# A change to a kernel

A Trainium2 kernel in raw Bass. Each change is traced through the code before it is run; then its result is given, and at the end why.

## The inputs

From the reference program:

~~~python
kernel_name = 'mk_adaln_d2_jaxref_r8_2eeb36'
~~~

The reference program's inputs, by name, type and shape:

~~~text
L0_attn_x: float32 [16, 512, 128]
L0_attn_Wq: float32 [128, 512]
L0_attn_Wk: float32 [128, 512]
L0_attn_Wv: float32 [128, 512]
L0_attn_Wout: float32 [512, 128]
L0_attn_bout: float32 [128]
L0_ffn_w_gate: float32 [128, 8]
L0_ffn_w_expert: float32 [128, 128]
L0_ffn_b_expert: float32 [128]
L0_c: float32 [16, 128]
L0_wmod: float32 [128, 768]
L1_attn_Wq: float32 [128, 128]
L1_attn_Wk: float32 [128, 128]
L1_attn_Wv: float32 [128, 128]
L1_attn_bias_table: float32 [255, 16]
L1_attn_ln_gamma: float32 [128]
L1_attn_ln_beta: float32 [128]
L1_ffn_w_router: float32 [128, 8]
L1_ffn_w_gating: float32 [128, 8]
L1_ffn_w_gate: float32 [8, 128, 512]
L1_ffn_w_up: float32 [8, 128, 512]
L1_ffn_w_down: float32 [8, 512, 128]
L1_c: float32 [16, 128]
L1_wmod: float32 [128, 768]
~~~

## The kernel

This version passes the check below. Parts that the changes do not touch are left out, as marked.

~~~python
import numpy as np
import concourse.bass as bass
from concourse import mybir
from concourse.alu_op_type import AluOpType as ALU
from contextlib import ExitStack
F32 = mybir.dt.float32
F32R = mybir.dt.float32r
I32 = mybir.dt.int32
ACT = mybir.ActivationFunctionType
X = mybir.AxisListType.X
B, S, D = 16, 512, 128
P = 128
NC = S // P
EPS = 1e-5
H0, DH0 = 8, 64
PAIRS = H0 // 2
# ... lines 17 to 20 left out
G, HG = 4, 4
# ... lines 22 to 25 left out
FC = FF // P
TEMP = 0.1
NU = 3
NF = E1 * FC
def attention0_steps():
    steps = [("v0", 0), ("proj0", 0), ("v0", 1), ("proj0", 1)]
    steps += [("max0", 0, k) for k in range(4)] + [("mt0", 0)]
    for p in range(PAIRS):
        for jc in range(NC):
            steps.append(("sc0", p, jc))
            if p + 1 < PAIRS:
                steps.append(("max0", p + 1, jc))
            if jc:
                steps.append(("pv0", p, jc - 1))
        if p + 2 < PAIRS:
            steps.append(("proj0", p + 2))
        steps.append(("pv0", p, NC - 1))
        if p + 1 < PAIRS:
            steps.append(("mt0", p + 1))
        steps.append(("z0", p))
    return steps
def attention1_steps():
    steps = [("proj1", 0), ("v1",), ("tv",), ("proj1", 1)]
    steps += [("max1", 0, k) for k in range(8)] + [("mt1", 0)]
    for g in range(G):
        for jc in range(NC):
            steps += [("sc1", g, jc, 0), ("sc1", g, jc, 1)]
            if g + 1 < G:
                steps += [("max1", g + 1, 2 * jc), ("max1", g + 1, 2 * jc + 1)]
            if jc:
                steps.append(("pv1", g, jc - 1))
            if jc == 1 and g:
                steps.append(("nat", g - 1))
        if g + 2 < G:
            steps.append(("proj1", g + 2))
        steps.append(("pv1", g, NC - 1))
        if g + 1 < G:
# ... lines 63 to 71 stand in the diff
        if n < NF:
            steps.append(("gu", n))
# ... lines 74 to 81 stand in the diff
class Phase:
    def __init__(self, steps, a, f):
        self.steps, self.a, self.f = steps, a, f
        using = [s for s in steps if s[0] in UNITS]
        first = -len(using) % NU
        self.slot, self.before, last = {}, {}, [None] * NU
# ... lines 88 to 91 left out
class Signal:
    def __init__(self, sem, per):
        self.sem, self.per = sem, per
    def wait(self, eng, batch, n=0):
        assert -self.per <= n < self.per
        if isinstance(batch, int) and batch * self.per + n + 1 <= 0:
            return
        eng.wait_ge(self.sem, batch * self.per + (n + 1))
class Chain:
    def __init__(self, sem, per):
        self.sem, self.per, self.n = sem, per, 0
    def start(self):
        self.n = 0
    def link(self, ins):
        self.n += 1
        ins.then_inc(self.sem, 1)
    def wait(self, eng, batch):
        eng.wait_ge(self.sem, batch * self.per + self.n)
    def end(self):
        assert self.n == self.per, (self.sem, self.n)
def build_program(nc, x, cT, wmod, wqkv0, wout0, bout0, wg0, we0, be0, wqk1, wv1T, table, t_last,
                  gamma, beta, wr1, wgu1, wd1, out):
    ctx = ExitStack()
    with ctx:
        def sb(name, shape, dt=F32):
            return ctx.enter_context(nc.sbuf_tensor(name, shape, dt))
        def sem(name):
            return ctx.enter_context(nc.semaphore(name))
        def signal(name, per):
            return Signal(sem(name), per)
# ... lines 122 to 136 left out
        ident = sb("ident", [P, P])
# ... lines 138 to 141 left out
        neghalf = sb("neghalf", [P, NC])
        sT = sb("sT", [P, 2, B])
        modc = sb("modc", [P, 8, B])
        gam = sb("gam", [P, D])
        bet = sb("bet", [P, D])
# ... lines 147 to 152 stand in the diff
        ve = sb("ve", [P, NC])
        idle = sb("idle", [1, 2])
        rstd = sb("rstd", [P, NC])
        nrm = sb("nrm", [P, NC, D])
        h32 = sb("h32", [P, S])
        hT = sb("hT", [P, 2, S], F32R)
        gbo = sb("gbo", [P, D])
        xres = sb("xres", [P, NC, D])
# ... lines 161 to 163 left out
        PS = sb("PS", [P, 2, S])
        oT = sb("oT", [P, PAIRS, S])
# ... lines 166 to 177 left out
        g1 = sb("g1", [P, D])
        fT = sb("fT", [P, 2, S], F32R)
        xf = sb("xf", [P, NC, D])
        gbf = sb("gbf", [P, D])
        cw = sb("cw", [P, NC, E1])
        hs = sb("hs", [P, 4, S])
        acc = sb("acc", [P, NC, D])
        ws = sb("ws", [P, 2, 2, 2, FF // 2], F32R)
        V1 = V[:, :, :].rearrange("p c (h m) -> p c h m", h=H1)
        X1 = [qk[:, i, 0, 0, :] for i in range(2)]
        K1 = [qk[:, i, 2:4, :, :].rearrange("p a b n -> p (a b) n") for i in range(2)]
        OT = [oT[:, 0:2, :].rearrange("p a n -> p (a n)")[:, 0:S + 2 * P],
# ... lines 190 to 195 stand in the diff
        raw1 = stage[:, 2560:2816].rearrange("p (a b) -> p a b", a=2)
        rawt = stage[0:H1, 2816:3200]
        craw = stage[:, 3200:3200 + 2 * B].rearrange("p (a b) -> p a b", a=2)
        cth = stage[:, 3232:3232 + 2 * B].rearrange("p (a b) -> p a b", a=2)
        t0 = stage[0:H1, 3264:3265]
        tabx = nc.dram_tensor("tabx", (H1, 384), F32).ap()
# ... lines 202 to 208 left out
        s_ffn = sem("loaded_ffn")
        s_tab = sem("loaded_table")
        s_tabx = sem("table_spread")
        s_const = sem("constants")
        s_gconst = sem("pool_constants")
        s_sel = sem("selector_rows")
        s_th = sem("tanh_c")
        s_silu = sem("silu_c")
        s_pm = sem("mod_products")
        s_modc = sem("mod_columns")
# ... lines 219 to 225 stand in the diff
        mt0_ps = signal("mt0_ps", PAIRS)
        sc0_ps = signal("sc0_ps", NC * PAIRS)
        pv0_ps = signal("pv0_ps", NC * PAIRS)
        z0_ps = signal("z0_ps", PAIRS)
# ... lines 230 to 234 left out
        proj1_ps = signal("proj1_ps", G)
        max1_ps = signal("max1_ps", 8 * G)
        mt1_ps = signal("mt1_ps", G)
        sc1_ps = signal("sc1_ps", 2 * NC * G)
        pv1_ps = signal("pv1_ps", NC * G)
        d1_ps = signal("d1_ps", G)
        nat_ps = signal("nat_ps", G)
# ... lines 242 to 249 stand in the diff
        p0_up = signal("p0_up", NC * PAIRS)
        e0_up = signal("e0_up", 1)
        v1_up = signal("v1_up", 1)
        tv_up = signal("tv_up", 1)
        hi1_up = signal("hi1_up", 2 * G)
        m1_up = signal("m1_up", G)
        p1_up = signal("p1_up", 2 * NC * G)
        ot1_up = signal("ot1_up", 2 * G)
# ... lines 258 to 266 stand in the diff
        o0_up = signal("o0_up", PAIRS)
        ga0_up = signal("ga0_up", 1)
        d0_up = signal("d0_up", 1)
        cs_up = signal("cs_up", 1)
        kept_up = signal("kept_up", 1)
        y0_up = signal("y0_up", 1)
# ... lines 273 to 300 stand in the diff
        def freed_by(s):
            k = s[0]
# ... lines 303 to 309 stand in the diff
                return lo0_up, 4 * s[1] + 3, "a"
            if k == "max0":
                return max0_up, 4 * s[1] + s[2], "a"
            if k == "mt0":
# ... lines 314 to 316 left out
            if k == "z0":
                return rz0_up, s[1], "a"
            if k == "out0":
                return ga0_up, 0, "a"
            if k == "gate0":
# ... lines 322 to 326 left out
            if k == "tv":
                return tv_up, 0, "a"
            if k == "proj1":
                return lo1_up, 2 * s[1] + 1, "a"
            if k == "max1":
                return max1_up, 8 * s[1] + s[2], "a"
            if k == "mt1":
# ... lines 334 to 336 left out
            if k == "d1":
                return ot1_up, 2 * s[1] + 1, "a"
# ... lines 339 to 345 stand in the diff
        def run(eng, parts, chains=()):
            def walk(phase):
                for c in chains:
                    c.start()
                for s in phase.steps:
                    if s[0] in parts:
                        parts[s[0]](phase, *s[1:])
            walk(first)
            with eng.Fori(1, B) as t:
                walk(Phase(LOOP_STEPS, t, t - 1))
            walk(last)
        def unit(ph, *s):
            return ring[ph.slot[s]]
        def as32(ap):
            return ap.bitcast(F32)
        block = ctx.enter_context(nc.Block())
        @block.sync
        def _(sp):
            xv = x.rearrange("b (c p) d -> b p c d", p=P)
            ov = out.rearrange("b (c p) d -> b p c d", p=P)
            sp.dma_start(xin[:, :, :], xv[0]).then_inc(x_in.sem, 16)
            sp.dma_start(craw, cT).then_inc(s_mod, 16)
# ... lines 368 to 371 left out
            for k in range(2):
                sp.dma_start(wgate[:, :, k, :], wmod[:, :, 2 + 3 * k, :]).then_inc(s_mod, 16)
            sp.dma_start(raw0, wqkv0).then_inc(s_wq, 16)
            for dst, src in ((wo[:, :, :], wout0.rearrange("(a p) d -> p a d", p=P)),
# ... lines 376 to 380 left out
                sp.dma_start(dst, src).then_inc(s_small, 16)
            sp.dma_start(raw1, wqk1).then_inc(s_w1, 16)
            sp.wait_ge(s_tab, 1)
            sp.dma_start(rawt[:, P:P + TAB], table).then_inc(s_tabx, 16)
# ... lines 385 to 399 stand in the diff
                t, i = ph.a, p % 2
                for h in range(2):
                    r, o = (slice(0, 64), slice(64, 128)) if h == 0 else (slice(64, 128), slice(0, 64))
                    hi0_up.wait(sp, t, 4 * p + h)
                    sp.dma_start(as32(qk[0:64, i, 2, h, :]), as32(qk[r, i, 0, h, :])
                                 ).then_inc(dup0[i][h].sem, 16)
                    hi0_up.wait(sp, t, 4 * p + 2 + h)
                    sp.dma_start(as32(qk[o, i, 1, h, :]), as32(qk[r, i, 1, h, :])
                                 ).then_inc(dup0[i][h].sem, 16)
            def down(ph, n):
                if n == NF - 1:
# ... lines 411 to 417 stand in the diff
            pool.memset(upper[:, :], 1.0).then_inc(s_gconst, 1)
            pool.memset(mask[:, :], 1.0).then_inc(s_gconst, 1)
            pool.wait_ge(s_gconst, 3)
            pool.affine_select(out=ident[:, :], in_=ident[:, :], compare_op=ALU.not_equal, fill=1.0,
                               base=0, pattern=[[-1, P]], channel_multiplier=1).then_inc(s_gconst, 1)
            pool.affine_select(out=upper[:, :], in_=upper[:, :], compare_op=ALU.is_ge, fill=0.0,
                               base=0, pattern=[[1, P]], channel_multiplier=-1).then_inc(s_gconst, 1)
            for qd in range(3):
                for lo in (True, False):
                    mk = mask[QR * qd:QR * qd + QR, :]
                    pool.affine_select(out=mk, in_=mk, compare_op=ALU.is_ge, fill=0.0,
                                       base=0 if lo else DH1 - 1, pattern=[[-DH1 if lo else DH1, HG]],
                                       channel_multiplier=1 if lo else -1).then_inc(s_gconst, 1)
                    pool.wait_ge(s_gconst, 6 + 2 * qd + (not lo))
            pool.memset(neghalf[:, :], -0.5).then_inc(s_gconst, 1)
            for e in range(E0):
                pool.memset(rev[:, e:e + 1], float(E0 - e)).then_inc(s_gconst, 1)
            pool.memset(cs[:, 0, :], 0.0).then_inc(s_gconst, 1)
            pool.memset(rawt, 0.0).then_inc(s_tab, 1)
            def hold(chain, batch):
                if chain.n:
                    chain.wait(pool, batch)
                k = int(chain is hold_f)
                chain.link(pool.tensor_tensor(idle[0:1, k:k + 1], neghalf[0:1, 0:1], neghalf[0:1, 0:1],
                                              ALU.mult))
            def gates_step(ph):
# ... lines 444 to 450 stand in the diff
                                 .broadcast_to([96, 2, 2, S])).then_inc(sel_up.sem, 1)
                gates_ps.wait(pool, t, -1)
                hhi_up.wait(pool, t, -1)
                hold(hold_a, ph.a)
# ... lines 455 to 461 stand in the diff
                pool.tensor_tensor(gbo[:, :], gates[:, 0, :], bo[:, :], ALU.mult).then_inc(pool_a.sem, 1)
                pool_a.n += 1
                pool_a.wait(pool, t)
# ... lines 465 to 472 stand in the diff
                    return
                p0_up.wait(pool, t, NC * p + jc)
                if jc == 1:
                    if p:
                        z0_ps.wait(pool, t, p - 1)
                    pool.tensor_tensor(PS[:, :, :], Pt[:, 0, :, :], Pt[:, 1, :, :], ALU.add
                                       ).then_inc(ps0_up.sem, 1)
                else:
                    ps0_up.wait(pool, t, 3 * p + jc - 2)
                    pool.tensor_tensor(PS[:, :, :], PS[:, :, :], Pt[:, jc, :, :], ALU.add
                                       ).then_inc(ps0_up.sem, 1)
            def out0(ph):
# ... lines 485 to 487 left out
            def v1(ph):
                t = ph.a
                v1_up.wait(pool, t)
                pool.tensor_tensor(vt.rearrange("p c (h m) -> p c h m", h=H1), V1[:, :, :, 0:DH1],
                                   t254[:, :, :].unsqueeze(1).broadcast_to([P, NC, H1, DH1]),
                                   ALU.mult).then_inc(vt_up.sem, 1)
                pool.tensor_tensor(g1[:, :], gates[:, 2, :], gam[:, :], ALU.mult).then_inc(g1_up.sem, 1)
                pool.tensor_tensor(gbo[:, :], gates[:, 2, :], bet[:, :], ALU.mult).then_inc(pool_a.sem, 1)
                pool_a.n += 1
                pool_a.wait(pool, t)
                nrm_up.wait(pool, t, 2)
                pool.tensor_tensor(xres[:, :, :], xres[:, :, :],
                                   gbo[:, :].unsqueeze(1).broadcast_to([P, NC, D]), ALU.add
                                   ).then_inc(xb_up.sem, 1)
            def proj1(ph, g):
                t = ph.a
                lo1_up.wait(pool, t, 2 * g + 1)
                hold(hold_a, ph.a)
                for h in range(HG):
# ... lines 507 to 523 stand in the diff
                    e, q, i = m // 4, (m // 2) % 2, (m // 2) % 2
                    if m >= 4:
                        gu_ps.wait(pool, f, m - 3)
                        hold(hold_f, f)
                    src = wgu[:, e, :, q * 256:(q + 1) * 256]
                    pool.tensor_copy(ws[:, i, 0, :, :], src).then_inc(ws_up.sem, 1)
                    ws_up.wait(pool, f, m)
                    pool.tensor_tensor(ws[:, i, 1, :, :], src, as32(ws[:, i, 0, :, :]), ALU.subtract
                                       ).then_inc(ws_up.sem, 1)
            pool.wait_ge(s_gconst, 21)
            for i in range(2):
                pool.wait_ge(s_sel, i + 1)
# ... lines 536 to 543 stand in the diff
            act.wait_ge(s_mod, 80)
# ... lines 545 to 562 stand in the diff
            def proj0(ph, p):
                proj0_ps.wait(act, ph.a, p)
                u, i = unit(ph, "proj0", p), p % 2
# ... lines 566 to 569 left out
            def mt0(ph, p):
                mt0_ps.wait(act, ph.a, p)
                u = unit(ph, "mt0", p)
                act.activation(qk[64:66, p % 2, 2, :, :], u[0:2, 0, :].unsqueeze(1).broadcast_to([2, 2, S]),
                               COPY).then_inc(m0_up.sem, 1)
            def sc0(ph, p, jc):
# ... lines 576 to 580 left out
                act.activation(Pt[:, jc, :, :], unit(ph, "sc0", p, jc)[:, :, :], EXP,
                               scale=SCALE0).then_inc(p0_up.sem, 1)
            def gate0(ph):
                d0_up.wait(act, ph.a)
                act.activation(sm2[:, :, 0, :], sm[:, :, 0, :], EXP).then_inc(e0_up.sem, 1)
            def v1(ph):
# ... lines 587 to 590 left out
            def tv_step(ph):
                tv_ps.wait(act, ph.a)
                act.activation(tv[:, :], unit(ph, "tv")[:, 0, 0:D], COPY).then_inc(tv_up.sem, 1)
            def proj1(ph, g):
# ... lines 595 to 601 left out
            def mt1(ph, g):
                mt1_ps.wait(act, ph.a, g)
                act.activation(X1[g % 2][96:100, :], unit(ph, "mt1", g)[0:4, 0, :], COPY).then_inc(m1_up.sem, 1)
            def sc1(ph, g, jc, hp):
# ... lines 606 to 609 left out
                act.activation(Pt[:, n % 4, :, :], unit(ph, "sc1", g, jc, hp)[:, :, :], EXP,
                               scale=SCALE1).then_inc(p1_up.sem, 1)
            def d1(ph, g):
                t = ph.a
                pv1_ps.wait(act, t, NC * g + NC - 1)
                act.activation(OT[g % 2][:, 0:S], O[:, :], COPY).then_inc(ot1_up.sem, 1)
# ... lines 616 to 628 stand in the diff
            run(act, {"ht": ht, "v0": v0, "proj0": proj0, "mt0": mt0, "sc0": sc0, "gate0": gate0, "v1": v1,
                      "tv": tv_step, "proj1": proj1, "mt1": mt1, "sc1": sc1, "d1": d1, "route": route, "gu": gu})
        @block.vector
        def _(dve):
            dve.memset(ones[:, :], 1.0).then_inc(s_const, 1)
            for i in range(2):
                dve.memset(as32(qk[:, i, :, :, :]), 0.0).then_inc(s_sel, 1)
            dve.wait_ge(s_th, 1)
            dve.scalar_tensor_tensor(cth, cth, 1.0, craw, ALU.add, ALU.mult).then_inc(s_silu, 1)
            dve.wait_ge(s_silu, 1)
            dve.tensor_scalar(sT[:, :, :], cth, 0.5, None, ALU.mult).then_inc(s_silu, 1)
# ... lines 640 to 642 left out
            dve.tensor_tensor(w0[:, 1, :], raw0, as32(w0[:, 0, :]), ALU.subtract).then_inc(s_wsp, 1)
# ... lines 644 to 651 left out
            mp = ring[0][:, 0, 0:8 * B].rearrange("p (k b) -> p k b", k=8)
            dve.tensor_copy(modc[:, 0::2, :], mp[:, 0::2, :]).then_inc(s_modc, 1)
            dve.tensor_scalar(modc[:, 1::2, :], mp[:, 1::2, :], 1.0, None, ALU.add).then_inc(s_modc, 1)
            dve.wait_ge(s_tabx, 16)
            dve.tensor_copy(t0, rawt[:, P:P + 1]).then_inc(s_init, 1)
            dve.wait_ge(s_init, 1)
            dve.tensor_scalar(rawt[:, P:P + TAB], rawt[:, P:P + TAB], t0, None, ALU.subtract).then_inc(s_tab, 1)
            dve.wait_ge(s_small, 160)
            dve.tensor_copy(t254[:, :, :], tlast[:, :].unsqueeze(2).broadcast_to([P, H1, DH1])).then_inc(s_init, 1)
            A = dve_a
            def gates_step(ph):
                t = ph.a
                gates_ps.wait(dve, t)
                xb_up.wait(dve, t, -1)
                gbf_up.wait(dve, t, -1)
                gp = unit(ph, "gates")[:, 0, :].rearrange("p (k d) -> p k d", k=4)
                A.link(dve.tensor_scalar(nrm[:, :, :], gp, 0.0, 0.5, ALU.is_ge, ALU.subtract))
                A.wait(dve, t)
                A.link(dve.scalar_tensor_tensor(gates[:, :, :], nrm[:, :, :], 4.0, gp, ALU.mult, ALU.mult))
                A.wait(dve, t)
# ... lines 672 to 686 stand in the diff
                A.wait(dve, t)
                dve.tensor_copy(ve[0:1, 0:1], st[0:1, 0, 0:1])
                for c in range(NC):
# ... lines 690 to 709 stand in the diff
                u = unit(ph, "proj0", p)
                for h in range(2):
                    r, o = (slice(0, 64), slice(64, 128)) if h == 0 else (slice(64, 128), slice(0, 64))
                    hi0_up.wait(dve, t, 4 * p + h)
                    dve.tensor_tensor(qk[o, i, 0, h, :], u[r, 0, :], as32(qk[r, i, 0, h, :]), ALU.subtract
                                      ).then_inc(lo0_up.sem, 1)
                for h in range(2):
# ... lines 717 to 720 left out
                    dve.tensor_tensor(qk[0:64, i, 3, h, :], u[r, 1, :], as32(qk[r, i, 1, h, :]), ALU.subtract
                                      ).then_inc(lo0_up.sem, 1)
            def max0(ph, p, k):
                t = ph.a
                h, half = k // 2, k % 2
                max0_ps.wait(dve, t, 4 * p + k)
                dve.tensor_reduce(nm0[:, p % 2, 2 * half:2 * half + 2, h], unit(ph, "max0", p, k)[:, :, :], X,
                                  ALU.max, negate=True).then_inc(max0_up.sem, 1)
            def z0(ph, p):
                t = ph.a
                z0_ps.wait(dve, t, p)
                dve.reciprocal(rz0[:, :], unit(ph, "z0", p)[:, 0, :]).then_inc(rz0_up.sem, 1)
                rz0_up.wait(dve, t, p)
                dve.tensor_tensor(oT[:, p, :], O[:, :], rz0[:, :], ALU.mult).then_inc(o0_up.sem, 1)
            def wide(g):
                return g.unsqueeze(1).broadcast_to([P, NC, D])
            def out0(ph):
# ... lines 738 to 740 left out
                dve.tensor_tensor(nrm[:, :, :], y, wide(gates[:, 0, :]), ALU.mult).then_inc(ga0_up.sem, 1)
# ... lines 742 to 747 left out
            def gate0(ph):
# ... lines 749 to 753 left out
                dve.tensor_tensor(sm[:, :, 0, :], lg, w8(sc4[:, 0, :]), ALU.subtract).then_inc(d0_up.sem, 1)
# ... lines 755 to 773 left out
            def pos(ph):
# ... lines 775 to 793 left out
            def proj1(ph, g):
# ... lines 795 to 802 left out
            def max1(ph, g, k):
                t = ph.a
                h, half = k // 2, k % 2
                max1_ps.wait(dve, t, 8 * g + k)
                dve.tensor_reduce(nm1[:, g % 2, 2 * half:2 * half + 2, h], unit(ph, "max1", g, k)[:, :, :], X,
                                  ALU.max, negate=True).then_inc(max1_up.sem, 1)
            def nat(ph, g):
                t = ph.a
                nat_ps.wait(dve, t, g)
                u = unit(ph, "nat", g)
                o = u[:, 0, :].rearrange("p (c q m) -> p c q m", c=NC, q=HG)
                d = u[:, 1, 0:2 * P].rearrange("p (c q m) -> p c q m", c=2, q=HG)
                a = att[:, :, QR * g:QR * g + QR].rearrange("p c (q m) -> p c q m", q=HG)
                A.link(dve.reciprocal(rz1[:, :, :], o[:, :, :, DH1]))
                A.wait(dve, t)
                A.link(dve.tensor_tensor(a, o[:, :, :, 0:DH1],
# ... lines 819 to 842 stand in the diff
                A.link(dve.tensor_reduce(sc4[:, 0:2, :].rearrange("p a c -> p (a c)"), lg, X, ALU.max))
                A.wait(dve, t)
                dve.tensor_tensor(d, lg, sc4[:, 0:2, :].rearrange("p a c -> p (a c)").unsqueeze(2)
                                  .broadcast_to([P, 2 * NC, E1]), ALU.subtract).then_inc(rt_up.sem, 1)
                er_up.wait(dve, t, 1)
                s2 = sc4[:, 2:4, :].rearrange("p a c -> p (a c)")
                A.link(dve.tensor_reduce(s2, sm2[:, :, :, :].rearrange("p c k e -> p (c k) e"), X, ALU.add))
                A.link(dve.tensor_tensor(sm3[:, :, :], sm2[:, :, 0, :], sm2[:, :, 1, :], ALU.mult))
                A.wait(dve, t)
                A.link(dve.reciprocal(s2, s2))
                A.wait(dve, t)
                s2v = s2.rearrange("p (c k) -> p c k", k=2)
                A.link(dve.tensor_tensor(sc4[:, 4, :], s2v[:, :, 0], s2v[:, :, 1], ALU.mult))
                A.wait(dve, t)
                A.link(dve.tensor_tensor(sm3[:, :, :], sm3[:, :, :], w8(sc4[:, 4, :]), ALU.mult))
                A.wait(dve, t)
                A.link(dve.tensor_reduce(sc4[:, 5, :], sm3[:, :, :], X, ALU.add))
                A.wait(dve, t)
                A.link(dve.tensor_scalar(sc4[:, 5, :], sc4[:, 5, :], 1e-9, None, ALU.add))
                A.wait(dve, t)
# ... lines 863 to 869 stand in the diff
                s = hs[:, n % 4, :]
                th_up.wait(dve, f, n)
                dve_f.link(dve.scalar_tensor_tensor(s, s, 1.0, u[:, 0, :], ALU.add, ALU.mult))
                dve_f.wait(dve, f)
                dve.scalar_tensor_tensor(s, s, 0.5, u[:, 1, :], ALU.mult, ALU.mult).then_inc(hs_up.sem, 1)
            def down(ph, n):
                f, e = ph.f, n // FC
                if n % FC != FC - 1:
                    return
# ... lines 879 to 885 stand in the diff
                    if e == 0:
                        i = dve.tensor_scalar(acc[:, c, :], Y[:, c, :], cw[:, c, e:e + 1], None, ALU.mult)
                    else:
                        i = dve.scalar_tensor_tensor(acc[:, c, :], Y[:, c, :], cw[:, c, e:e + 1], acc[:, c, :],
                                                     ALU.mult, ALU.add)
                i.then_inc(acc_up.sem, 1)
                if e == E1 - 1:
                    acc_up.wait(dve, f, e)
                    dve_f.link(dve.tensor_tensor(acc[:, :, :], acc[:, :, :], wide(gbf[:, :]), ALU.mult))
                    dve_f.wait(dve, f)
                    dve.tensor_tensor(acc[:, :, :], acc[:, :, :], xf[:, :, :], ALU.add).then_inc(fout_up.sem, 1)
                    dve_f.end()
            run(dve, {"gates": gates_step, "ln": ln, "ht": ht, "proj0": proj0, "max0": max0, "z0": z0,
# ... lines 899 to 901 left out
        def _(pe):
            def mm(o, lhsT, rhs, start=True, stop=True, **k):
                return pe.matmul(o, lhsT, rhs, start=start, stop=stop, **k)
# ... lines 905 to 911 left out
            pe.wait_ge(s_gconst, 23)
# ... lines 913 to 915 left out
            def claim(ph, *s):
                prev, a, f = ph.before[s], ph.a, ph.f
                if prev is not None:
                    sig, n, stage = freed_by(prev)
                    sig.wait(pe, a if stage == "a" else f, n)
                elif ph is not first:
                    sig, n, stage = freed_by(first.last[ph.slot[s]])
                    if ph.a is None:
                        sig.wait(pe, B - 1, n)
                    else:
                        sig.wait(pe, ph.a, n - sig.per)
                return ring[ph.slot[s]]
            def split3(o, w_hi, w_lo, m_hi, m_lo):
                mm(o, w_hi, m_hi, stop=False)
                mm(o, w_lo, m_hi, start=False, stop=False)
                return mm(o, w_hi, m_lo, start=False)
            def gates_step(ph):
                t = ph.a
                u = claim(ph, "gates")
                modb_up.wait(pe, t, 0)
                for l in range(2):
                    i = mm(u[:, 0, 256 * l:256 * l + 256], scb[:, l, :],
                           wgate[:, l, :, :].rearrange("p k d -> p (k d)"))
# ... lines 939 to 948 stand in the diff
                hlo_up.wait(pe, t, 0)
                for k in range(2):
                    c = 2 * i2 + k
                    hi, lo = hT[:, 0, c * P:(c + 1) * P], hT[:, 1, c * P:(c + 1) * P]
                    i = split3(u[:, k, :], hi, lo, w0[:, 0, 1024:], w0[:, 1, 1024:])
                i.then_inc(v0_ps.sem, 1)
            def proj0(ph, p):
                t = ph.a
                u = claim(ph, "proj0", p)
                hlo_up.wait(pe, t, 0)
# ... lines 959 to 962 left out
            def max0(ph, p, k):
                t, b = ph.a, p % 2
                u = claim(ph, "max0", p, k)
                h, half = k // 2, k % 2
# ... lines 967 to 972 left out
            def mt0(ph, p):
# ... lines 974 to 990 left out
            def pv0(ph, p, jc):
# ... lines 992 to 1001 left out
            def z0(ph, p):
# ... lines 1003 to 1008 left out
            def out0(ph):
                t = ph.a
                u = claim(ph, "out0")
                o0_up.wait(pe, t, PAIRS - 1)
# ... lines 1013 to 1017 left out
            def gate0(ph):
                t = ph.a
                u = claim(ph, "gate0")
                h32_up.wait(pe, t, 1)
# ... lines 1022 to 1027 left out
            def pos(ph):
# ... lines 1029 to 1034 left out
            def v1(ph):
                u = claim(ph, "v1")
                h32_up.wait(pe, ph.a, 2)
# ... lines 1038 to 1046 left out
            def proj1(ph, g):
                t = ph.a
                u = claim(ph, "proj1", g)
                hlo_up.wait(pe, t, 1)
# ... lines 1051 to 1055 left out
            def max1(ph, g, k):
                t, b = ph.a, g % 2
                u = claim(ph, "max1", g, k)
                h, half = k // 2, k % 2
# ... lines 1060 to 1065 left out
            def mt1(ph, g):
# ... lines 1067 to 1078 left out
            def pv1(ph, g, jc):
# ... lines 1080 to 1086 left out
                for h in range(HG):
                    i = mm(O[QR * h:QR * h + QR, :], V1[:, jc, HG * g + h, :], Pt[:, (n + h // 2) % 4, h % 2, :],
                           start=jc == 0, stop=jc == NC - 1)
                i.then_inc(pv1_ps.sem, 1)
            def d1(ph, g):
# ... lines 1092 to 1098 stand in the diff
                    mm(u[r, 0, 0:2 * P], V1[:, 3, hh, :], biasd[:, hh, :], stop=False)
                    i = mm(u[r, 0, P:2 * P], V1[:, 2, hh, :], biasd[:, hh, 0:P], start=False)
                i.then_inc(d1_ps.sem, 1)
            def nat(ph, g):
                t = ph.a
                u = claim(ph, "nat", g)
                ot1_up.wait(pe, t, 2 * g + 1)
                for c in range(6):
                    i = pe.transpose(u[:, c // NC, (c % NC) * P:(c % NC + 1) * P],
# ... lines 1108 to 1125 stand in the diff
                    i = split3(u[:, k, :], ws[:, i2, 0, k, c0:c0 + P], ws[:, i2, 1, k, c0:c0 + P],
                               fT[:, 0, :], fT[:, 1, :])
                i.then_inc(gu_ps.sem, 1)
            def down(ph, n):
# ... lines 1130 to 1133 left out
                for c in range(NC):
                    i = mm(Y[:, c, :], hs[:, n % 4, c * P:(c + 1) * P], wd[:, e, fc, :],
# ... lines 1136 to 1177 left out
~~~

## The check

Each version is built for the chip and then run in the instruction-level simulator with its race detector on. The run must end, and the outputs must be finite and agree with the reference within bounds. A version can fail by a data race, a semaphore race, a deadlock, NaN or inf, wrong values, a read of memory that it has not written, or a refusal by the build. The simulator fills memory that was never written with NaN and refuses most reads of bytes that still belong to an earlier tile.

## Change 1, to the kernel above

~~~diff
--- before.py
+++ after.py
@@ -63,9 +63,6 @@
             steps.append(("mt1", g + 1))
         steps.append(("d1", g))
     return steps + [("nat", G - 1)]
-A_STEPS = ([("load",), ("gates",), ("ln", 0), ("ht", 0)] + attention0_steps()
-           + [("out0",), ("ln", 1), ("ht", 1), ("gate0",), ("pos",), ("ln", 2), ("ht", 2)]
-           + attention1_steps() + [("post1",), ("ln", 4), ("ht", 3), ("route",)])
 def mixture_steps():
     steps = []
     for n in range(NF + 2):
@@ -74,8 +71,28 @@
         if n >= 2:
             steps.append(("down", n - 2))
     return steps
-F_STEPS = mixture_steps()
-LOOP_STEPS = F_STEPS + A_STEPS
+A_STEPS = ([("load",), ("ln", 0), ("gates",), ("xp",), ("ht", 0)] + attention0_steps()
+           + [("out0",), ("ln", 1), ("ht", 1), ("gate0",), ("pos",), ("ln", 2), ("ht", 2)]
+           + attention1_steps())
+F_STEPS = [("post1",), ("ln", 4), ("ht", 3), ("route",)] + mixture_steps()
+AFTER = {("ln", 0): [("post1",)], ("proj0", 0): [("ln", 4)], ("proj0", 1): [("ht", 3)],
+         ("max0", 0, 1): [("route",)]}
+CHUNKS = {("mt0", 0): 1, ("z0", 3): 2, ("out0",): 1, ("ln", 1): 1, ("gate0",): 1, ("pos",): 1,
+          ("ln", 2): 2, ("proj1", 0): 1, ("max1", 0, 3): 1, ("mt1", 0): 1}
+CHUNKS.update({("pv0", p, jc): 1 for p in range(PAIRS) for jc in (0, 2)})
+CHUNKS.update({("pv1", g, jc): 1 for g in range(G) for jc in (0, 1, 2)})
+def loop_steps():
+    steps, rest = [], mixture_steps()
+    for s in A_STEPS:
+        steps.append(s)
+        steps += AFTER.get(s, [])
+        for _ in range(CHUNKS.get(s, 0)):
+            steps.append(rest.pop(0))
+            if rest[0][0] == "down":
+                steps.append(rest.pop(0))
+    return steps + rest
+LOOP_STEPS = loop_steps()
+assert len(LOOP_STEPS) == len(A_STEPS) + len(F_STEPS)
 UNITS = {"gates": 1, "ht": 1, "v0": 1, "proj0": 1, "max0": 1, "mt0": 1, "sc0": 1, "z0": 1, "out0": 1,
          "gate0": 1, "pos": 1, "v1": 1, "tv": 1, "proj1": 1, "max1": 1, "mt1": 1, "sc1": 1, "d1": 1,
          "nat": 1, "route": 1, "gu": 1}
@@ -147,6 +164,7 @@
         xin = sb("xin", [P, NC, D])
         scb = sb("scb", [P, 2, P])
         modb = sb("modb", [P, 8])
+        modf = sb("modf", [P, 2])
         gates = sb("gates", [P, 4, D])
         st = sb("st", [P, NC, 6])
         mv = sb("mv", [P, NC, 2])
@@ -190,6 +208,8 @@
               oT[:, 2:4, :].rearrange("p a n -> p (a n)")[:, 0:S + 2 * P]]
         att = rz0[:, :].rearrange("p (c d) -> p c d", c=NC)
         vt = PS[:, 0, :].rearrange("p (c d) -> p c d", c=NC)
+        fn = acc
+        fh = hs[:, 0, :]
         stage = Pt[:, :, :, :].rearrange("p a b n -> p (a b n)")
         raw0 = stage[:, 0:1536]
         rawm = stage[:, 1536:2560].rearrange("p (a b) -> p a b", a=8)
@@ -219,7 +239,8 @@
         s_wsp = sem("weights_split")
         s_init = sem("vector_init")
         gates_ps = signal("gates_ps", 1)
-        ht_ps = signal("ht_ps", 4)
+        ht_ps = signal("ht_ps", 3)
+        htf_ps = signal("htf_ps", 1)
         v0_ps = signal("v0_ps", 2)
         proj0_ps = signal("proj0_ps", PAIRS)
         max0_ps = signal("max0_ps", 4 * PAIRS)
@@ -242,8 +263,10 @@
         route_ps = signal("route_ps", 1)
         gu_ps = signal("gu_ps", NF)
         down_ps = signal("down_ps", NF)
-        h32_up = signal("h32_up", 4)
-        hhi_up = signal("hhi_up", 3)
+        h32_up = signal("h32_up", 3)
+        h32f_up = signal("h32f_up", 1)
+        hhi_up = signal("hhi_up", 2)
+        hhif_up = signal("hhif_up", 1)
         v0_up = signal("v0_up", 2)
         hi0_up = signal("hi0_up", 4 * PAIRS)
         m0_up = signal("m0_up", PAIRS)
@@ -258,9 +281,12 @@
         er_up = signal("er_up", 2)
         th_up = signal("th_up", NF)
         gates_up = signal("gates_up", 1)
-        ve_up = signal("ve_up", 5)
-        nrm_up = signal("nrm_up", 5)
-        hlo_up = signal("hlo_up", 3)
+        ve_up = signal("ve_up", 3)
+        vef_up = signal("vef_up", 2)
+        nrm_up = signal("nrm_up", 3)
+        nrmf_up = signal("nrmf_up", 2)
+        hlo_up = signal("hlo_up", 2)
+        hlof_up = signal("hlof_up", 1)
         lo0_up = signal("lo0_up", 4 * PAIRS)
         max0_up = signal("max0_up", 4 * PAIRS)
         rz0_up = signal("rz0_up", PAIRS)
@@ -273,28 +299,30 @@
         lo1_up = signal("lo1_up", 2 * G)
         max1_up = signal("max1_up", 8 * G)
         att_up = signal("att_up", G)
+        xf_up = signal("xf_up", 1)
         rt_up = signal("rt_up", 1)
         cw_up = signal("cw_up", 1)
         hs_up = signal("hs_up", NF)
         acc_up = signal("acc_up", E1)
         fout_up = signal("fout_up", 1)
-        dve_a = Chain(sem("vector_a"), 45)
-        dve_f = Chain(sem("vector_f"), NF + 1)
+        dve_a = Chain(sem("vector_a"), 29)
+        dve_f = Chain(sem("vector_f"), NF + 16)
         sel_up = signal("sel_up", 1)
         modb_up = signal("modb_up", 2)
         xp_up = signal("xp_up", 1)
-        rstd_up = signal("rstd_up", 5)
+        rstd_up = signal("rstd_up", 3)
+        rstdf_up = signal("rstdf_up", 2)
         ps0_up = signal("ps0_up", 3 * PAIRS)
         ones1_up = signal("ones1_up", 1)
         vt_up = signal("vt_up", 1)
         km_up = signal("km_up", HG * G)
         g1_up = signal("g1_up", 1)
         xb_up = signal("xb_up", 1)
-        gbf_up = signal("gbf_up", 1)
+        gbf_up = signal("gbf_up", 2)
         ws_up = signal("ws_up", 4 * E1)
         pool_a = Chain(sem("pool_a"), 2)
-        hold_a = Chain(sem("pool_hold_a"), 8)
-        hold_f = Chain(sem("pool_hold_f"), 14)
+        hold_a = Chain(sem("pool_hold_a"), 7)
+        hold_f = Chain(sem("pool_hold_f"), 15)
         x_in = signal("x_in", 16)
         dup0 = [[signal(f"dup0_{i}{h}", 32 * PAIRS // 2) for h in range(2)] for i in range(2)]
         stored = signal("stored", 16)
@@ -303,7 +331,7 @@
             if k == "gates":
                 return gates_up, 0, "a"
             if k == "ht":
-                return (h32_up, 1, "a") if s[1] == 1 else (hhi_up, {0: 0, 2: 1, 3: 2}[s[1]], "a")
+                return {0: (hhi_up, 0, "a"), 1: (h32_up, 1, "a"), 2: (hhi_up, 1, "a"), 3: (hhif_up, 0, "f")}[s[1]]
             if k == "v0":
                 return v0_up, s[1], "a"
             if k == "proj0":
@@ -339,7 +367,7 @@
             if k == "nat":
                 return att_up, s[1], "a"
             if k == "route":
-                return rt_up, 0, "a"
+                return rt_up, 0, "f"
             return hs_up, s[1], "f"
         first = Phase(A_STEPS, 0, None)
         last = Phase(F_STEPS, None, B - 1)
@@ -385,15 +413,15 @@
             sp.dma_start(wgu[:, :, :, :], wgu1).then_inc(s_ffn, 16)
             sp.dma_start(wd[:, :, :, :], wd1).then_inc(s_ffn, 16)
             sp.wait_ge(s_tab, 2)
-            sp.dma_start(tabx, rawt).then_inc(s_tabx, 16)
-            sp.wait_ge(s_tabx, 32)
+            sp.dma_start(tabx, rawt).then_inc(stored.sem, 16)
+            sp.wait_ge(stored.sem, 16)
             sp.dma_start(biasd[:, :, :], bass.AP(tensor=tabx.tensor, offset=0,
                                                  ap=[[1, P], [384, H1], [1, 2 * P]])).then_inc(s_tabx, 16)
             def load(ph):
                 t = ph.a
                 if isinstance(t, int):
                     return
-                nrm_up.wait(sp, t, -5)
+                nrm_up.wait(sp, t, -3)
                 xp_up.wait(sp, t, -1)
                 sp.dma_start(xin[:, :, :], xv[t]).then_inc(x_in.sem, 16)
             def proj0(ph, p):
@@ -411,7 +439,7 @@
                     fout_up.wait(sp, ph.f, 0)
                     sp.dma_start(ov[ph.f], acc[:, :, :]).then_inc(stored.sem, 16)
             run(sp, {"load": load, "proj0": proj0, "down": down})
-            sp.wait_ge(stored.sem, 16 * B)
+            sp.wait_ge(stored.sem, 16 * (B + 1))
         @block.gpsimd
         def _(pool):
             pool.memset(ident[:, :], 0.0).then_inc(s_gconst, 1)
@@ -444,7 +472,6 @@
                 t = ph.a
                 if isinstance(t, int):
                     pool.wait_ge(s_modc, 2)
-                    pool.wait_ge(s_gconst, 23)
                 sc1_ps.wait(pool, t, -1)
                 hold(hold_a, ph.a)
                 pool.tensor_copy(qk[0:96, :, 3, :, :], ident[0:96, 64:66].unsqueeze(1).unsqueeze(3)
@@ -455,7 +482,10 @@
                 pool.tensor_copy(scb[:, :, :], sT[:, :, bass.ds(t, 1)].broadcast_to([P, 2, P])
                                  ).then_inc(modb_up.sem, 1)
                 pool.tensor_copy(modb[:, :].unsqueeze(2), modc[:, :, bass.ds(t, 1)]).then_inc(modb_up.sem, 1)
+            def xp(ph):
+                t = ph.a
                 gates_up.wait(pool, t, 0)
+                xf_up.wait(pool, t, -1)
                 x_in.wait(pool, t, 15)
                 if isinstance(t, int):
                     pool.wait_ge(s_small, 160)
@@ -465,8 +495,9 @@
                 pool.tensor_tensor(xres[:, :, :], xin[:, :, :], gbo[:, :].unsqueeze(1).broadcast_to([P, NC, D]),
                                    ALU.add).then_inc(xp_up.sem, 1)
             def ln(ph, n):
-                ve_up.wait(pool, ph.a, n)
-                pool.tensor_tensor(rstd[:, :], ve[:, :], neghalf[:, :], ALU.pow).then_inc(rstd_up.sem, 1)
+                sig, up, batch = (ve_up, rstd_up, ph.a) if n < 3 else (vef_up, rstdf_up, ph.f)
+                sig.wait(pool, batch, n % 3)
+                pool.tensor_tensor(rstd[:, :], ve[:, :], neghalf[:, :], ALU.pow).then_inc(up.sem, 1)
             def pv0(ph, p, jc):
                 t = ph.a
                 if jc == 0:
@@ -507,17 +538,15 @@
                     pool.tensor_scalar(K1[g % 2][0:96, h, :], as32(ks[:, :]), mask[:, h:h + 1], 1.0,
                                        ALU.mult, ALU.mult).then_inc(km_up.sem, 1)
             def post1(ph):
+                fout_up.wait(pool, B - 1, -1) if ph.a is None else ve_up.wait(pool, ph.a, 0)
+                hold(hold_f, ph.f)
+                pool.tensor_copy(gbf[:, :], gates[:, 3, :]).then_inc(gbf_up.sem, 1)
+                pool.tensor_copy(modf[:, :], modb[:, 6:8]).then_inc(gbf_up.sem, 1)
                 ln(ph, 3)
-            def route(ph):
-                t = ph.a
-                if isinstance(t, int):
-                    pool.wait_ge(s_ffn, 32)
-                else:
-                    stored.wait(pool, t, -1)
-                hold(hold_a, ph.a)
-                pool.tensor_copy(gbf[:, :], gates[:, 3, :]).then_inc(gbf_up.sem, 1)
             def gu(ph, n):
                 f = ph.f
+                if n == 0:
+                    pool.wait_ge(s_ffn, 32)
                 for m in ((0, 2) if n == 0 else (n + 2,)):
                     if m % 2 or m >= NF:
                         continue
@@ -536,8 +565,9 @@
                 pool.tensor_copy(K1[i][96:128, :, :],
                                  ident[96:128, 96:96 + HG].unsqueeze(2).broadcast_to([32, HG, S])
                                  ).then_inc(s_gconst, 1)
-            run(pool, {"gates": gates_step, "ln": ln, "pv0": pv0, "out0": out0, "v1": v1, "proj1": proj1,
-                       "post1": post1, "route": route, "gu": gu}, [pool_a, hold_a, hold_f])
+            pool.wait_ge(s_gconst, 23)
+            run(pool, {"gates": gates_step, "xp": xp, "ln": ln, "pv0": pv0, "out0": out0, "v1": v1, "proj1": proj1,
+                       "post1": post1, "gu": gu}, [pool_a, hold_a, hold_f])
         @block.scalar
         def _(act):
             ID, EXP, TANH, COPY = ACT.Identity, ACT.Exp, ACT.Tanh, ACT.Copy
@@ -545,18 +575,22 @@
             act.activation(cth, craw, TANH, scale=0.5).then_inc(s_th, 1)
             def ht(ph, l):
                 t = ph.a
+                u = unit(ph, "ht", l)
+                if l == 3:
+                    htf_ps.wait(act, ph.f)
+                    gbf_up.wait(act, ph.f, 1)
+                    s, c = modf[:, 0:1], modf[:, 1:2]
+                    act.activation(fh, u[:, 0, :], ID, bias=s, scale=c).then_inc(h32f_up.sem, 1)
+                    act.activation(fT[:, 0, :], u[:, 0, :], ID, bias=s, scale=c).then_inc(hhif_up.sem, 1)
+                    return
                 ht_ps.wait(act, t, l)
                 if l == 0:
                     modb_up.wait(act, t, 1)
-                u = unit(ph, "ht", l)
                 k = 2 * l
                 s, c = modb[:, k:k + 1], modb[:, k + 1:k + 2]
-                if l == 3 and not isinstance(t, int):
-                    fout_up.wait(act, t, -1)
                 act.activation(h32[:, :], u[:, 0, :], ID, bias=s, scale=c).then_inc(h32_up.sem, 1)
                 if l != 1:
-                    dst = fT if l == 3 else hT
-                    act.activation(dst[:, 0, :], u[:, 0, :], ID, bias=s, scale=c).then_inc(hhi_up.sem, 1)
+                    act.activation(hT[:, 0, :], u[:, 0, :], ID, bias=s, scale=c).then_inc(hhi_up.sem, 1)
             def v0(ph, i):
                 v0_ps.wait(act, ph.a, i)
                 act.activation(V[:, 2 * i:2 * i + 2, :], unit(ph, "v0", i)[:, :, :], COPY).then_inc(v0_up.sem, 1)
@@ -616,13 +650,14 @@
                 d1_ps.wait(act, t, g)
                 act.activation(OT[g % 2][:, S:S + 2 * P], unit(ph, "d1", g)[:, 0, 2 * P - 1::-1], COPY).then_inc(ot1_up.sem, 1)
             def route(ph):
-                t = ph.a
-                rt_up.wait(act, t)
+                rt_up.wait(act, ph.f)
                 act.activation(sm2[:, :, 0, :], sm[:, :, 0, :], EXP).then_inc(er_up.sem, 1)
                 act.activation(sm2[:, :, 1, :], sm[:, :, 1, :], EXP, scale=1.0 / TEMP).then_inc(er_up.sem, 1)
             def gu(ph, n):
                 f = ph.f
                 gu_ps.wait(act, f, n)
+                if n == 0:
+                    route_ps.wait(act, f)
                 if n >= 4:
                     down_ps.wait(act, f, n - 4)
                 act.activation(hs[:, n % 4, :], unit(ph, "gu", n)[:, 0, :], TANH, scale=0.5).then_inc(th_up.sem, 1)
@@ -672,15 +707,13 @@
                 dve.scalar_tensor_tensor(gates[:, :, :], gates[:, :, :], 0.5, nrm[:, :, :], ALU.max,
                                          ALU.mult).then_inc(gates_up.sem, 1)
             def ln(ph, n):
-                t = ph.a
+                if n < 3:
+                    t, A, up, back, done, to = ph.a, dve_a, ve_up, rstd_up, nrm_up, nrm
+                else:
+                    t, A, up, back, done, to = ph.f, dve_f, vef_up, rstdf_up, nrmf_up, fn
                 if n == 0:
                     x_in.wait(dve, t, 15)
-                if n == 3:
-                    src = att
-                elif n == 4:
-                    src = xf
-                else:
-                    src = xin if n == 0 else xres
+                src = (xin, xres, xres, att, xf)[n]
                 for c in range(NC):
                     i = dve.bn_stats(st[:, c, :], src[:, c, :])
                 A.link(i)
@@ -690,20 +723,22 @@
                     i = dve.bn_aggr(mv[:, c, :], st[:, c, :])
                 A.link(i)
                 A.wait(dve, t)
-                dve.tensor_scalar(ve[:, :], mv[:, :, 1], EPS, None, ALU.add).then_inc(ve_up.sem, 1)
-                rstd_up.wait(dve, t, n)
-                for c in range(NC):
-                    i = dve.tensor_scalar(nrm[:, c, :], src[:, c, :], mv[:, c, 0:1], rstd[:, c:c + 1],
+                dve.tensor_scalar(ve[:, :], mv[:, :, 1], EPS, None, ALU.add).then_inc(up.sem, 1)
+                back.wait(dve, t, n % 3)
+                for c in range(NC):
+                    i = dve.tensor_scalar(to[:, c, :], src[:, c, :], mv[:, c, 0:1], rstd[:, c:c + 1],
                                           ALU.subtract, ALU.mult)
-                i.then_inc(nrm_up.sem, 1)
+                i.then_inc(done.sem, 1)
             def ht(ph, l):
                 t = ph.a
                 if l == 1:
                     return
-                k = {0: 0, 2: 1, 3: 2}[l]
-                hhi_up.wait(dve, t, k)
-                dst = fT if l == 3 else hT
-                dve.tensor_tensor(dst[:, 1, :], h32[:, :], as32(dst[:, 0, :]), ALU.subtract
+                if l == 3:
+                    hhif_up.wait(dve, ph.f)
+                    dve.tensor_tensor(fT[:, 1, :], fh, as32(fT[:, 0, :]), ALU.subtract).then_inc(hlof_up.sem, 1)
+                    return
+                hhi_up.wait(dve, t, l // 2)
+                dve.tensor_tensor(hT[:, 1, :], h32[:, :], as32(hT[:, 0, :]), ALU.subtract
                                   ).then_inc(hlo_up.sem, 1)
             def proj0(ph, p):
                 t, i = ph.a, p % 2
@@ -819,24 +854,25 @@
                                          rz1[:, :, :].unsqueeze(3).broadcast_to([P, NC, HG, DH1]), ALU.mult))
                 A.wait(dve, t)
                 dve.tensor_tensor(a[:, 0:2], a[:, 0:2], d[:, :, :, 0:DH1], ALU.add).then_inc(att_up.sem, 1)
+                if g == G - 1:
+                    A.end()
             def post1(ph):
-                t = ph.a
-                tv_up.wait(dve, t)
-                att_up.wait(dve, t, G - 1)
+                f, A = ph.f, dve_f
+                tv_up.wait(dve, f)
+                att_up.wait(dve, f, G - 1)
                 A.link(dve.tensor_tensor(att, att, wide(tv[:, :]), ALU.add))
-                A.wait(dve, t)
+                A.wait(dve, f)
+                stored.wait(dve, f, 15)
                 ln(ph, 3)
-                nrm_up.wait(dve, t, 3)
-                g1_up.wait(dve, t)
-                A.link(dve.tensor_tensor(nrm[:, :, :], nrm[:, :, :], wide(g1[:, :]), ALU.mult))
-                A.wait(dve, t)
-                xb_up.wait(dve, t)
-                if not isinstance(t, int):
-                    fout_up.wait(dve, t, -1)
-                A.link(dve.tensor_tensor(xf[:, :, :], nrm[:, :, :], xres[:, :, :], ALU.add))
-                A.wait(dve, t)
+                nrmf_up.wait(dve, f, 0)
+                g1_up.wait(dve, f)
+                A.link(dve.tensor_tensor(fn[:, :, :], fn[:, :, :], wide(g1[:, :]), ALU.mult))
+                A.wait(dve, f)
+                xb_up.wait(dve, f)
+                dve.tensor_tensor(xf[:, :, :], fn[:, :, :], xres[:, :, :], ALU.add).then_inc(xf_up.sem, 1)
+                xf_up.wait(dve, f)
             def route(ph):
-                t = ph.a
+                t, A = ph.f, dve_f
                 route_ps.wait(dve, t)
                 lg = unit(ph, "route")[:, 0, 0:NC * 2 * E1].rearrange("p (c k e) -> p (c k) e", c=NC, k=2)
                 d = sm[:, :, :, :].rearrange("p c k e -> p (c k) e")
@@ -863,7 +899,6 @@
                 A.link(dve.reciprocal(sc4[:, 6, :], sc4[:, 5, :]))
                 A.wait(dve, t)
                 dve.tensor_tensor(cw[:, :, :], sm3[:, :, :], w8(sc4[:, 6, :]), ALU.mult).then_inc(cw_up.sem, 1)
-                A.end()
             def gu(ph, n):
                 f = ph.f
                 u = unit(ph, "gu", n)
@@ -879,7 +914,7 @@
                 down_ps.wait(dve, f, n)
                 if e == 0:
                     cw_up.wait(dve, f)
-                    gbf_up.wait(dve, f)
+                    gbf_up.wait(dve, f, 1)
                 else:
                     acc_up.wait(dve, f, e - 1)
                 for c in range(NC):
@@ -939,10 +974,14 @@
                 i.then_inc(gates_ps.sem, 1)
             def ht(ph, l):
                 u = claim(ph, "ht", l)
-                nrm_up.wait(pe, ph.a, (0, 1, 2, 4)[l])
-                for c in range(NC):
-                    i = pe.transpose(u[:, 0, c * P:(c + 1) * P], nrm[:, c, :], ident[:, :])
-                i.then_inc(ht_ps.sem, 1)
+                if l < 3:
+                    nrm_up.wait(pe, ph.a, l)
+                else:
+                    nrmf_up.wait(pe, ph.f, 1)
+                src, up = (nrm, ht_ps) if l < 3 else (fn, htf_ps)
+                for c in range(NC):
+                    i = pe.transpose(u[:, 0, c * P:(c + 1) * P], src[:, c, :], ident[:, :])
+                i.then_inc(up.sem, 1)
             def v0(ph, i2):
                 t = ph.a
                 u = claim(ph, "v0", i2)
@@ -1092,7 +1131,7 @@
                 t = ph.a
                 u = claim(ph, "d1", g)
                 if isinstance(t, int) and g == 0:
-                    pe.wait_ge(s_tabx, 48)
+                    pe.wait_ge(s_tabx, 32)
                 for h in range(HG):
                     hh = HG * g + h
                     r = slice(QR * h, QR * h + QR)
@@ -1108,18 +1147,17 @@
                                      OT[g % 2][:, c * P:(c + 1) * P], ident[:, :])
                 i.then_inc(nat_ps.sem, 1)
             def route(ph):
-                t = ph.a
                 u = claim(ph, "route")
-                h32_up.wait(pe, t, 3)
-                for c in range(NC):
-                    i = mm(u[:, 0, 16 * c:16 * c + 16], h32[:, c * P:(c + 1) * P],
+                h32f_up.wait(pe, ph.f)
+                for c in range(NC):
+                    i = mm(u[:, 0, 16 * c:16 * c + 16], fh[:, c * P:(c + 1) * P],
                            wr[:, :, :].rearrange("p k e -> p (k e)"))
                 i.then_inc(route_ps.sem, 1)
             def gu(ph, n):
                 f = ph.f
                 u = claim(ph, "gu", n)
                 if n == 0:
-                    hlo_up.wait(pe, f, 2)
+                    hlof_up.wait(pe, f)
                 i2, c0 = (n // 2) % 2, 128 * (n % 2)
                 ws_up.wait(pe, f, 2 * (n // 2) + 1)
                 for k in range(2):
~~~

### Trace

**Step 1. Hunks in order.**
- Steps: `A_STEPS` becomes `load, ln 0, gates, xp, ht 0, ...`. `post1, ln 4, ht 3, route` move to `F_STEPS`. `loop_steps()` interleaves them with mixture chunks.
- Buffers: new `modf` [P,2]; views `fn = acc` and `fh = hs[:, 0, :]`.
- Semaphores: ht, h32, hhi, ve, nrm, hlo and rstd are each split into an A signal and an F signal. `xf_up` is new, and `gbf_up` per becomes 2. Chains become 29, NF+16, 7 and 15.
- `freed_by`: ht 3 and route go to stage "f".
- SP: the table spread counts on `stored`; load waits `nrm_up` -3; the final count is B+1.
- Pool: `xp` is split out of gates. `post1` copies gbf and modf. The `s_gconst` 23 wait moves before `run`.
- Scalar: ht 3 uses modf, fh and fT; gu 0 waits `route_ps`.
- Vector: `ln` picks signals and a destination by n; `post1` uses fn; `A.end()` moves to the last `nat`.
- PE: ht 3 reads fn; route reads fh; the d1 table wait becomes 32.

**Step 2. Chain counts.** Do 29 and NF+16 agree with the links? The old total is 45. Visible links are gates 2, five ln at 2 each, nat 2 times 4, post1 3 and route 9, which is 32. So 13 lie in left-out lines (out0, gate0, pos). The new A total is 2 + 6 + 8 + 13 = 29. The new F total is NF+1, plus 4 for ln 3 and ln 4, 2 for post1 (the xf link became `xf_up`) and 9 for route, giving NF+16. Both asserts hold. For Pool, one hold moved from the route step (`hold_a`) to `post1` (`hold_f`), so 7 and 15 agree.

**Step 3. Table counts.** `tabx` now increments `stored` by 16, so `s_tabx` gets 16 from the table load and 16 from biasd. PE waits 32, which is right. `stored.wait(dve, f, 15)` means 16f+16. At f=0 that is the spread alone; at f=1 it is the spread and store 0. This guards acc, reused as fn, against the previous store. The end wait 16(B+1) matches B stores and one spread.

**Step 4. modb and gates[:, 3] against the next batch.** In the loop at t=1 the Pool order is ln 0, post1 (f=0), gates. `modf` is copied from `modb[:, 6:8]` before Pool's gates step rewrites modb. `gates` is rewritten by Vector, which first executes `gbf_up.wait(dve, t, -1)`. With per 2 and n=-1 that is 2t = 2, met after both copies of f=0. The line covers it.

**Step 5. st, mv, ve and rstd shared by ln 0 and ln 3.** Both run on Vector, one after the other. ln 3 writes st and mv only after `A.wait(dve, f)` on a link issued after ln 0's last instruction. Pool writes rstd for ln 3 only after `vef_up`, which Vector raises later still. Pool's read of ve for ln 0 ended before `back.wait` passed. No conflict.

**Step 6. xres.** Pool's xp at t rewrites xres while post1 (f=t-1) reads it. `xf_up.wait(pool, t, -1)` asks for t, and xf of f=t-1 raises it to t. Ordered.

**Step 7. nrm under the new order.** Moving ln 0 ahead of gates raises a question: does the gates step use anything that ln 0 produced? Vector's ln 0, with `to = nrm`, writes
`dve.tensor_scalar(to[:, c, :], src[:, c, :], mv[:, c, 0:1], rstd[:, c:c + 1], ...)`
and its last instruction raises `nrm_up`. Vector's next step in the first walk is `gates_step`, whose unchanged line is
`A.link(dve.tensor_scalar(nrm[:, :, :], gp, 0.0, 0.5, ALU.is_ge, ALU.subtract))`.
That overwrites all of nrm, [P, 4, 128], with ±0.5 as a sign scratch. The next line multiplies nrm by 4·gp, and the one after reads nrm again with `ALU.max, ALU.mult`. The old order ran gates first, so the scratch was dead before ln 0 wrote nrm. Now the reader of ln 0's result, PE's `ht 0`, comes after gates in the step list.

**Step 8. Does any wait separate the two?** First walk, t=0. On PE, `gates_step` claims a slot, waits `modb_up`, issues its matmuls, and the last raises `gates_ps` to 1. PE then enters `ht(ph, 0)`. `claim` finds no previous unit for the second slot of `first`, so there is no wait. Then `nrm_up.wait(pe, 0, 0)` asks for 1, which is met once ln 0 has finished; on Vector that precedes gates. PE then issues
`pe.transpose(u[:, 0, c * P:(c + 1) * P], src[:, c, :], ident[:, :])` with src = nrm.

Vector's gates step waits `gates_ps` (1), `xb_up` at n=-1 (nothing at t=0) and `gbf_up` at n=-1 (0). It then writes nrm. Nothing makes Vector wait for `ht_ps` before that write, and nothing makes PE wait for `gates_up` before ht 0. The four transposes on PE wait only `nrm_up` and stand behind the gates matmuls, and Vector's write of the same nrm bytes is released by the gates matmuls, so they may run at the same time. The Trainium skill states that the engines are independent and ordered only by semaphores.

**Step 9. Could the loop iterations be ordered by the slot claim instead?** At a later t, `claim("ht", 0)` waits for whatever freed its slot, which is a step of the previous iteration or an earlier one in the list, and gates occupies a different slot. With NU = 3 consecutive units take different slots, so the claim for ht 0 does not wait on gates' release. The first walk already meets the conflict in any case.

**Step 10. Remaining places.** The moved `s_gconst` wait of 23 stands after the Pool setup that raises it and before any use in `run`. gu 0 on Scalar waits `route_ps` before overwriting `hs[:, 0]`, which PE's route reads as fh; Vector's read of fh precedes `hlof_up`, which PE's gu 0 awaits. In the first walk neither post1 nor route runs. Nothing printed blocks ln 0, PE gates or Vector gates at t=0: ln 0 needs only xin and Pool's pow, and Pool reaches gates afterwards. So the run should get as far as the conflict.

**Step 11. Weighing.** The build-time counts agree, and no earlier hang shows in the printed lines. The first fault met is in the first batch: Vector's gates scratch writes nrm while PE transposes nrm for ht 0, with no semaphore between them. Whichever lands first, the pair is unordered, so a race report is the forecast; wrong values in h would follow from the same cause but be met later.

Verdict before the run: it fails with a data race (chance of passing: 3 in 100).

### Result

The version failed with a data race.

~~~text
RaceCondition: Single-core race (core 0)
WRITE(nrm) without proper synchronization with prior op READ(nrm) which is PE instruction #11, but this WRITE is only synchronized with PE instructions through #10.
Prior Instruction I-3263 :  PE Matmult wait:S[nrm_up]>=1 out=[dt.float32@ring1_set:[[1024, 128], [1, 128]]] in=[dt.float32@ident_set:[[128, 128], [1, 128]], dt.float32@nrm_set:[[512, 128], [1, 128]]] start_tensor_calc=True stop_tensor_calc=True is_transpose=True tile_size=(128, 128) tile_position=(0, 0) 
Current Instruction I-1780 : DVE TensorScalarPtr wait:S[gates_ps]>=1 out=[dt.float32@nrm_set:[[512, 128], [1, 512]]] in=[dt.float32@ring0_set:[[1024, 128], [1, 512]], 0, 0.5] op0=AluOpType.is_ge reverse0=False op1=AluOpType.subtract reverse1=False apply_transpose=False is_tensor_scalar_addr=False is_scalar_tensor_tensor=False is_tensor_tensor_scan=False negate_second_output=False  update:S[vector_a]++1
~~~

## Trying a fix

Step 8 found this fault: I-3263 is PE's ht 0 transpose reading nrm, released by nrm_up>=1, and I-1780 is Vector's gates scratch write, released by gates_ps>=1. Instruction #10 is synchronized, #11 is not. Vector needs ht_ps for ht 0 before overwriting nrm.

~~~diff
--- before.py
+++ after.py
@@ -700,4 +700,5 @@
                 xb_up.wait(dve, t, -1)
                 gbf_up.wait(dve, t, -1)
+                ht_ps.wait(dve, t, 0)
                 gp = unit(ph, "gates")[:, 0, :].rearrange("p (k d) -> p k d", k=4)
                 A.link(dve.tensor_scalar(nrm[:, :, :], gp, 0.0, 0.5, ALU.is_ge, ALU.subtract))
~~~

The wait asks for 3t+1, raised by the last ht 0 transpose, so all four reads precede the scratch write. It should not deadlock: PE's ht 0 needs ln 0, which Vector has finished, and a slot freed in the previous batch. The next ht_ps increment needs ln 1, which follows the wait. No chain count changes. The remaining risk is a second fault in the interleaved loop that the first walk hid, perhaps involving left-out lines. Chance of passing: 80 in 100.

The patched version passed the check.

The passing run confirms that the wait on `ht_ps` removes the reported race and that no second fault shows in this check; the patched version was not run on a chip. The patch cures the fault, because the scratch write now follows the reads. It gives up the overlap of Vector's gates arithmetic with PE's transposes for ht 0. A [P, 4, D] scratch view over a buffer that is dead during `gates_step` would be another mend.

## Why change 1 failed

The deciding rule is in the code and the message: a write that follows another engine's read of the same bytes must be ordered after that read. Before the change the gates scratch was dead before ln 0 filled `nrm`, and ht 0 waited on `nrm_up` from an ln 0 that Vector ran after gates.

A chip can be harmed: the Trainium skill says engines run in parallel and only semaphores order them, so ht 0 may transpose the ±0.5 scratch instead of the normalised rows (not run).

The trace in hindsight. The forecast was right. Steps 7 and 8 decided it, naming the write, the transposes and the missing wait. Step 9 holds: gates and ht 0 take different slots, `ring0` and `ring1` in the message. The chain totals recount: 2+6+8+13 = 29, and 1+4+2+9 = 16 beyond NF; the 13 was inferred by subtraction from 45, resting on left-out lines. The patched version keeps the constants 29 and NF+16 and passes, which bears that inference out, along with the findings of no conflict in steps 3 to 6.

To carry over. When a step is moved ahead of another on the same engine, check whether the step that now follows it writes the moved step's output buffer, as scratch or otherwise, and whether every reader of that output, on any engine, is ordered before that write.
